# A change to a kernel

A Trainium2 kernel in raw Bass. Each change is traced through the code before it is run; then its result is given, and at the end why.

## The inputs

From the reference program:

~~~python
kernel_name = 'mk_conv_preact_d4_conv_nchw16_r4_758e38'
~~~

The reference program's inputs, by name, type and shape:

~~~text
x: float32 [8, 16, 128, 128]
L0_conv_weights: float32 [16, 16, 3, 3]
L0_conv_biases: float32 [16]
L2_conv_weight: float32 [16, 16, 3, 3]
L3_conv_K: float32 [3, 3, 16, 16]
~~~

## The kernel

This version passes the check below. Parts that the changes do not touch are left out, as marked.

~~~python
import concourse.bass as bass
import numpy as np
from concourse import mybir
from contextlib import ExitStack
B, C, H, W = 8, 16, 128, 128
G = 8
GC = C // G
EPS = 1e-5
TAPS = 3
WIN = 8
OUT_ROWS = WIN - TAPS + 1
NBLK = -(-H // OUT_ROWS)
# ... lines 13 to 15 left out
SPLIT_G = [(0, 4), (4, 4), (8, 4), (12, 4), (16, 4), (20, 2)]
NG = len(SPLIT_G)
WN = TAPS * OP
NMAT = 4
ROUNDS = C // (2 * NMAT)
NCHK = C // NMAT
POWERS = 4
APPLIED = 4
# ... lines 24 to 27 left out
K_HOT = K_TAP + TAPS * OUT_ROWS
# ... lines 29 to 33 left out
def shape_constants():
    c = np.zeros((128, K_ALL), np.float32)
    q = np.arange(128)
    row, ch = q // C, q % C
# ... lines 38 to 49 left out
            res[r * C + k, 1, r - 1, k] = 1.0
    c[:, K_RES:K_RES + WN] = res.reshape(128, WN)
# ... lines 52 to 58 stand in the diff
    c[:, K_EDGE + 1] = row != WIN - 1
    c[:, K_EDGE + 2] = row == 0
    c[:, K_EDGE + 3] = row == WIN - 1
    return c
def at(per, b, n=0):
    return b * per + n
def wait(eng, sem, value):
    if isinstance(value, int) and value <= 0:
        return
    eng.wait_ge(sem, value)
def build(nc, x, w0, b0, w2, w3, consts, y, rows_dram):
    f32, f32r = mybir.dt.float32, mybir.dt.float32r
    ALU, ACT, AX = mybir.AluOpType, mybir.ActivationFunctionType, mybir.AxisListType
    ctx = ExitStack()
    with ctx:
        def sb(name, shape, dt=f32):
            return ctx.enter_context(nc.sbuf_tensor(name, shape, dt))
        def pb(name, shape):
            return ctx.enter_context(nc.psum_tensor(name, shape, f32))
        def sem(name):
            return ctx.enter_context(nc.semaphore(name))
# ... lines 80 to 85 left out
        onehot = cst[:, K_HOT:K_HOT + G]
        edge_keep = cst[:, K_EDGE:K_EDGE + 2]
        edge_drop = cst[:, K_EDGE + 2:K_EDGE + 4]
        ones_mean = sb("ones_mean", [128, 128])
        ones_var = sb("ones_var", [128, 128])
# ... lines 91 to 133 left out
        cA, cC = Conv("A", w0), Conv("C", w2)
        cD = Conv("D", w3, cA.d)
        cA1 = Lodger("A1", cA, cC)
        s_pad = sem("pad_C_ready")
        bias = sb("bias", [OP, 1])
        x1 = sb("x1", [H, C, W])
        x2 = sb("x2", [H, C, W])
# ... lines 141 to 146 stand in the diff
        tC = sb("tC", [128, 6, G])
        pick = sb("pick", [128, 2, G])
        RX, RY, RY2, RZ, RZ2, RC, VT = ([sb(f"{n}{s}", [128, NMAT, 128]) for s in range(2)]
# ... lines 150 to 156 left out
        scl = sb("scl", [128, 4, C])
        conv_ps = [pb(f"conv_ps{i}", [128, 4, W]) for i in range(2)]
        R_ps = [pb(f"R_ps{s}", [128, NMAT, 128]) for s in range(2)]
        V_ps = [pb(f"V_ps{s}", [128, NMAT, 128]) for s in range(2)]
        win_ps = pb("win_ps", [128, 512])
# ... lines 162 to 167 stand in the diff
        sC_bn, sC_sum, sC_ve, sC_sd = (sem(f"rows_C_{n}") for n in ("stat", "sum", "var", "sqrt"))
        s_chainB = sem("chain_B")
# ... lines 170 to 181 left out
        s_Rp = sem("R_product")
        s_Vp = sem("V_product")
        s_R = sem("R_ready")
        s_V = sem("V_ready")
        s_U = sem("U_ready")
        s_half = sem("y_plus_y2_ready")
        s_E = sem("z_plus_z2_ready")
        s_C3 = sem("y_y2_z_ready")
# ... lines 190 to 197 left out
        s_tail = [sem(f"last_win_D{p}_loaded") for p in range(3)]
# ... lines 199 to 201 left out
        def windows_of(groups):
            return sum(SPLIT_G[g][1] for g in groups)
# ... lines 204 to 210 stand in the diff
            second = isinstance(b, int) and b == 1
            win = (cA1 if second else cA).win
            by_sp, by_pool = (s_xsp1, s_xpool1) if second else (s_xsp, cA.s_win)
            if second:
                eng.wait_ge(s_zero, 2)
            else:
                wait(eng, cA.s_dl, at(NG, b - 1, g + 1))
            k0, kn = SPLIT_G[g]
# ... lines 219 to 224 left out
        def store_x1(sp, b):
# ... lines 226 to 228 left out
            for g, (k0, kn) in enumerate(SPLIT_G):
                sp.wait_ge(cA.s_out, at(NG, b, g + 1))
                regular = min(kn, NBLK - 1 - k0)
# ... lines 232 to 238 left out
        def load_x1(sp, b):
            wait(sp, s_keep, at(1, b))
            wait(sp, s_U, at(NCHK, b - 1, 2))
            sp.wait_ge(s_x1d, at(16 * n_x1d, b, 16 * n_x1d))
            for c0 in (0, C // 2):
# ... lines 244 to 249 stand in the diff
            sp.dma_start(rows_dram[1:H + 1, cs, :], x2[:, cs, :]).then_inc(s_xs, 16)
        def store_x2_edges(sp, b):
            sp.wait_ge(s_x2, at(NCHK, b, NCHK))
            sp.dma_start(rows_dram[0:1, :, :], x2[H - 1:H, :, :]).then_inc(s_xs, 16)
            sp.dma_start(rows_dram[H + 1:H + 2, :, :], x2[0:1, :, :]).then_inc(s_xs, 16)
        def load_x2(sp, b, g):
            if g == 0:
                wait(sp, cC.s_dl, at(NG, b))
                if isinstance(b, int) and b == 0:
                    sp.wait_ge(cA.s_dl, 2 * NG)
                sp.wait_ge(s_xs, at(16 * n_xs, b, 16 * n_xs))
            k0, kn = SPLIT_G[g]
            regular = min(kn, NBLK - 1 - k0)
# ... lines 263 to 269 stand in the diff
            sp.wait_ge(cC.s_out, at(NG, b, NG))
            wait(sp, cD.s_dl, at(NG, b))
            o, w, last = cC.out, cD.win, NBLK - 1
            above = window_row(last) - OUT_ROWS * (last - 1)
            below = OUT_ROWS * last - (LAST_ROW + 1)
            sp.dma_start(w[C:C + OP, :, :], o[:, :, :]).then_inc(cD.s_win, 16)
            sp.dma_start(w[0:C, 1:last, :], o[OP - C:OP, 0:last - 1, :]).then_inc(cD.s_win, 16)
            sp.dma_start(w[0:C, last, :], o[above * C:(above + 1) * C, last - 1, :]).then_inc(cD.s_win, 16)
            sp.dma_start(w[(WIN - 1) * C:, 0:last - 1, :], o[0:C, 1:last, :]).then_inc(cD.s_win, 16)
# ... lines 279 to 282 left out
        def windows_from_windows_last(sp):
            o, w, last = cC.out, cD.win, NBLK - 1
# ... lines 285 to 297 left out
        def store_y(sp, b, groups=range(NG), done=None):
# ... lines 299 to 301 left out
            wait(sp, s_ycol, at(1, b, 1))
            if 0 in groups:
                sp.dma_start(rows(H - 1, H), cC.out[OP - C:OP, NBLK - 1, :]).then_inc(s_yrow, 16)
            for g in groups:
                k0, kn = SPLIT_G[g]
                wait(sp, cD.s_out, at(NG, b, g + 1))
                for k in reversed(range(k0, k0 + kn)):
                    if k < NBLK - 1:
                        sp.dma_start(rows(OUT_ROWS * k, OUT_ROWS * (k + 1)), cD.out[:, k, :]).then_inc(done, 16)
# ... lines 311 to 322 stand in the diff
            def __call__(self, ins):
                self.n += 1
                ins.then_inc(self.s, 1)
                self.eng.wait_ge(self.s, at(self.per, self.b, self.n))
# ... lines 327 to 333 stand in the diff
        def shares(dve, link, c, b, main, last):
            rows, j = (OP, 2) if is_tail(c, b) else (128, 0)
            link(dve.tensor_tensor(col(c, PART, rows=rows), last, share[0:rows, j + 1:j + 2], ALU.mult))
            dve.scalar_tensor_tensor(col(c, SUM, rows=rows), main, share[0:rows, j:j + 1],
                                     col(c, PART, rows=rows), ALU.mult, ALU.add).then_inc(c.s_stat, 1)
        def win_stats_1(dve, c, b, *parts):
            n, last = (n_x3 if c is cD else n_x), NBLK // 3
            tail = is_tail(c, b)
            rows, src = (OP, cC.out) if tail else (128, c.win)
            for part in parts:
                turn = b if c is cD or (isinstance(b, int) and b == 0) else b - 1
                if c is cA1 and part < 2:
                    dve.wait_ge(*((s_xsp1, 16 * n_xs_sp), (s_xpool1, 16 * n))[part])
                elif c is cA and part == 0:
# ... lines 348 to 354 stand in the diff
                if part == 2:
                    link = Chain(dve, c.s_chain, NWIN, b)
                    link(dve.bn_stats(c.bn[0:rows, last, :], src[:, NBLK - 1, :]))
# ... lines 358 to 363 stand in the diff
            link = Chain(dve, c.s_chain, NWIN, b, NWIN_1)
            rows = OP if is_tail(c, b) else 128
            dve.wait_ge(c.s_sum, at(2, b, 1))
# ... lines 367 to 390 left out
        def last_window(dve, c):
            return dve.tensor_scalar(c.win[:, NBLK - 1, :], c.win[:, NBLK - 1, :], edge_keep[:, 1:2],
                                     col(c, ADD + 1), ALU.mult, ALU.add)
        def win_stats_3(dve, c, b):
            link = Chain(dve, c.s_chain, NWIN, b, NWIN_1 + NWIN_2)
# ... lines 396 to 402 stand in the diff
            if c is not cA1:
                wait(dve, c.s_acc, at(NG, b))
            if c is cC and isinstance(b, int) and b == 0:
# ... lines 406 to 410 left out
        def low_parts(dve, c, b, g):
            k0, kn = SPLIT_G[g]
            dve.wait_ge(c.s_dh, at(NG, b, g + 1))
            dve.scalar_tensor_tensor(c.d[:, 1, k0:k0 + kn, 1:W + 1], c.win[:, k0:k0 + kn, :], col(c, MEAN),
                                     c.d[:, 0, k0:k0 + kn, 1:W + 1].bitcast(f32),
                                     ALU.subtract, ALU.subtract).then_inc(c.s_dl, 1)
        def high_parts(act, c, b, g):
            k0, kn = SPLIT_G[g]
# ... lines 419 to 429 left out
            if g == 0:
                act.wait_ge(c.s_fix, at(1, b, 1))
                if c is not cA1:
                    wait(act, c.s_acc, at(NG, b))
                if c is cC and isinstance(b, int) and b == 0:
# ... lines 435 to 442 stand in the diff
            rows = OP if is_tail(c, b) else 128
            pe.wait_ge(c.s_stat, at(2, b, 1))
            pe.matmul(win_ps[:, 0:1], same_group[0:rows, :], col(c, SUM, rows=rows), start=True, stop=True)\
                .then_inc(c.s_sum, 1)
        def win_var(pe, c, b):
            rows = OP if is_tail(c, b) else 128
# ... lines 449 to 488 stand in the diff
            if g == 0:
                pe.wait_ge(c.s_w, at(1, b, 1))
            pe.wait_ge(c.s_dl, at(NG, b, g + 1))
            if c is cC:
                pe.wait_ge(s_pad, at(NG, b, g + 1))
            if beside and g < 2:
                pe.wait_ge(s_V0, at(NCHK, b + 1, 2 + g + 1))
            elif g >= 2:
                pe.wait_ge(c.s_out, at(NG, b, g - 1))
            elif prev is not None:
                pe.wait_ge(prev[0].s_out, at(NG, prev[1], NG - 1 + g))
            n = 0
            for dx in range(TAPS):
                for wp, dp in ((0, 0), (0, 1), (1, 0)):
                    ins = pe.matmul(conv_ps[g % 2][0:OP, 0:kn, :], c.w[:, wp, dx * OP:(dx + 1) * OP],
                                    c.d[:, dp, k0:k0 + kn, dx:dx + W], start=n == 0, stop=n == 8)
                    n += 1
            ins.then_inc(c.s_acc, 1)
        def conv_out(act, c, b, g):
            k0, kn = SPLIT_G[g]
# ... lines 509 to 535 left out
        per_R = NCHK * POWERS
# ... lines 537 to 539 left out
        def n_R(r, k, s):
            return 2 * POWERS * r + 2 * k + s + 1
# ... lines 542 to 571 left out
        def pe_norms(pe, b, prev, nxt):
            wait(pe, s_x2, at(NCHK, b))
            for ch in range(NCHK):
                if ch == NCHK - 1:
                    pe_gram(pe, b, 0)
                pe.wait_ge(s_DN, at(NCHK, b, ch + 1))
# ... lines 578 to 583 left out
                    ins = pe.transpose(T_ps[ch][:, m, :], DN[:, NMAT * ch + m, :], ident)
# ... lines 585 to 594 stand in the diff
                    pe.wait_ge(s_abs, at(1, b, 1))
                    pe.transpose(row_ps[0:2 * C, 128:256], sums[:, :, :].rearrange("p a c -> p (a c)"), ident)\
# ... lines 597 to 601 left out
        def products(pe, out, lhsT, rhs, done):
            for m in range(NMAT):
                ins = pe.matmul(out[:, m, :], lhsT[:, m, :], rhs[:, m, :], start=True, stop=True)
            ins.then_inc(done, 1)
        def pe_square(pe, b, r):
# ... lines 607 to 616 stand in the diff
                pe.wait_ge(s_R, at(per_R, b, n_R(r, k - 1, s)))
                products(pe, R_ps[s], (RY, RY, RZ)[k - 1][s], (RY, RY2, RZ)[k - 1][s], s_Rp)
        def pe_apply(pe, b, r, j):
            for s in range(2):
                ch = 2 * r + s
                if j == 1:
                    pe.wait_ge(s_R, at(per_R, b, n_R(r, POWERS - 1, s)))
                else:
                    pe.wait_ge((s_E, s_C3)[j - 2], at(NCHK, b, ch + 1))
                pe.wait_ge(s_V, at(per_V, b, n_V(r, j - 1, s)))
                products(pe, V_ps[s], (RZ2, RX, RC)[j - 1][s], V[ch] if j == 1 else VT[s], s_Vp)
# ... lines 628 to 635 stand in the diff
                    pe_gram(pe, i, j + 1)
# ... lines 637 to 670 stand in the diff
                conv_group(pe, cC, i, g, (cD, i - 1))
            win_mean(pe, cD, i)
            win_var(pe, cD, i)
            for g in range(NG):
                conv_group(pe, cD, i, g, (cC, i))
        def act_sqrt(act, s_ve, s_sd, out, in_, b):
            act.wait_ge(s_ve, at(1, b, 1))
            act.activation(out, in_, ACT.Sqrt).then_inc(s_sd, 1)
        def act_norms(act, b, prev, nxt):
# ... lines 680 to 695 stand in the diff
        def act_U(act, b, ch):
# ... lines 697 to 701 left out
        def act_DN(act, b, ch):
            if ch == 0:
                act.wait_ge(sB_bn, at(2, b, 2))
                wait(act, s_Gr, at(NCHK, b))
            for g in range(ch * NMAT // GC, (ch + 1) * NMAT // GC):
                ins = act.activation(DN[:, GC * g:GC * (g + 1), :], x1[:, GC * g:GC * (g + 1), :], ACT.Identity,
                                     bias=tB[:, 0, g:g + 1], scale=-1.0)
            ins.then_inc(s_DN, 1)
        def win_sqrt(act, c, b):
            act_sqrt(act, c.s_ve, c.s_sd, col(c, SD), col(c, VE), b)
        def keep_x1(act, b):
            wait(act, s_xs, at(16 * n_xs, b))
            c1 = NMAT * NCHK // 2
            act.activation(x2[:, c1:C, :], x1[:, c1:C, :], ACT.Copy).then_inc(s_keep, 1)
        def act_cycle(act, i, prev, nxt, nxt2):
            act_norms(act, i, prev, nxt)
            for k in range(POWERS):
                act_step(act, i, 0, k, 0)
                if k == 0:
                    act_U(act, i, 0)
# ... lines 722 to 761 stand in the diff
                high_parts(act, cC, i, g)
            for g in range(NG):
                conv_out(act, cC, i, g)
            win_sqrt(act, cD, i)
            for g in range(NG):
# ... lines 767 to 775 stand in the diff
                dve.wait_ge(s_DN, at(NCHK, b, ch + 1))
                dve.tensor_reduce(sums[:, 0, NMAT * ch:NMAT * (ch + 1)], DN[:, NMAT * ch:NMAT * (ch + 1), :],
# ... lines 778 to 808 stand in the diff
            if ch >= 2:
                dve.wait_ge(s_Vp, at(per_Vp, b, n_Vp(0, 2, s)))
            for m in range(NMAT):
                ins = dve.scalar_tensor_tensor(RX[s][:, m, :], R_ps[s][:, m, :],
                                               scl[:, 1, NMAT * ch + m:NMAT * ch + m + 1], ident,
                                               ALU.mult, ALU.subtract)
            ins.then_inc(s_R0, 1)
        def dve_step(dve, b, r, j, s):
            ch = 2 * r + s
            dve.wait_ge(s_Vp, at(per_Vp, b, n_Vp(r, j, s)))
            if j == 0:
                dve.wait_ge(s_V0s, at(NCHK, b, ch + 1))
                if ch == 0:
                    dve.wait_ge(s_sc, at(1, b, 1))
                for m in range(NMAT):
                    ins = dve.scalar_tensor_tensor(V[ch][:, m, :], V_ps[s][:, m, :],
                                                   scl[:, 2, NMAT * ch + m:NMAT * ch + m + 1],
                                                   U[ch][:, m, :], ALU.mult, ALU.add)
                ins.then_inc(s_V, 1)
            elif j < APPLIED - 1:
                dve.wait_ge(s_V, at(per_V, b, n_V(r, 0, s)))
                dve.tensor_tensor(VT[s][:, :, :], V_ps[s][:, :, :], V[ch][:, :, :], ALU.add).then_inc(s_V, 1)
            else:
                dve.wait_ge(s_U, at(NCHK, b, ch + 1))
                if ch == 0:
                    wait(dve, s_xs, at(16 * n_xs, b))
# ... lines 835 to 855 stand in the diff
            n = (cA, cC, cD).index(c) * (2 * TAPS - 1) + (2 * dy if dy else 1)
            dve.tensor_tensor(
                tmp if dy else base,
                c.compact[:, dy, :, :].unsqueeze(2).broadcast_to([128, TAPS, OUT_ROWS, C]),
                tap_mask[:, dy, :].unsqueeze(1).unsqueeze(3).broadcast_to([128, TAPS, OUT_ROWS, C]),
                ALU.mult).then_inc(s_toep, 1)
            dve.wait_ge(s_toep, n)
            if dy:
# ... lines 864 to 958 stand in the diff
            for g in range(NG):
# ... lines 960 to 965 left out
        def pool_pads(pool, b, *groups):
            for g in groups:
                k0, kn = SPLIT_G[g]
# ... lines 969 to 972 left out
        def pool_add(pool, b, ch):
# ... lines 974 to 976 left out
            kept = x1 if ch < 2 else x2
# ... lines 978 to 995 stand in the diff
            pool_powers(pool, i, 0)
# ... lines 997 to 1058 left out
        def _(act):
# ... lines 1060 to 1070 left out
            for g in range(3, NG):
                high_parts(act, cA1, 1, g)
# ... lines 1073 to 1092 stand in the diff
            for g in range(NG):
                low_parts(dve, cA1, 1, g)
        @block.vector
        def _(dve):
            for c in (cA, cA1, cD):
                dve.memset(c.win[:, 0, :], 0.0)
                dve.memset(c.win[:, NBLK - 1, :], 0.0).then_inc(s_zero, 1)
            dve.wait_ge(s_cst, 16)
            dve.wait_ge(s_wld, 16)
# ... lines 1102 to 1113 stand in the diff
        def _(pe):
            pe.wait_ge(s_cst, 16)
# ... lines 1116 to 1118 left out
            for g in range(NG):
                conv_group(pe, cA, 0, g, None)
                if g == 2:
                    win_mean(pe, cA1, 1)
                if g == 3:
# ... lines 1124 to 1132 stand in the diff
    import concourse.bacc as bacc
    from concourse.bass_utils import run_bass_kernel_spmd
# ... lines 1135 to 1152 left out
~~~

## The check

Each version is built for the chip and then run in the instruction-level simulator with its race detector on. The run must end, and the outputs must be finite and agree with the reference within bounds. A version can fail by a data race, a semaphore race, a deadlock, NaN or inf, wrong values, a read of memory that it has not written, or a refusal by the build. The simulator fills memory that was never written with NaN and refuses most reads of bytes that still belong to an earlier tile. The race detector takes semaphore waits and drains, with what follows from them, as order. Queue order serves between TensorE's matmuls and transposes, except in the row-tile case below; on another engine it does not order a compute instruction's write after an earlier compute instruction's read, whatever the distance. It also counts as data races, when nothing orders them, two engines on one PSUM bank and 32-partition quadrant, reads included; two matmuls from different row tiles of one tiling mode into one bank and quadrant; and two Pool instructions in which different Q7 cores both read or both write the same 16 partitions, the cores being counted from each operand's start partition. A wait on an engine's compute instruction covers its earlier compute instructions. Most reads of SBUF or PSUM bytes last written under another tensor's name are refused, padding included.

## Change 1, to the kernel above

~~~diff
--- before.py
+++ after.py
@@ -52,7 +52,7 @@
     tap = np.zeros((128, TAPS, OUT_ROWS), np.float32)
     for dy in range(TAPS):
         for r in range(OUT_ROWS):
-            tap[(row == r + dy), dy, r] = 1.0
+            tap[(row == r + dy), dy, r] = 2.0
     c[:, K_TAP:K_TAP + TAPS * OUT_ROWS] = tap.reshape(128, -1)
     c[q, K_HOT + ch // GC] = 1.0
     c[:, K_EDGE + 0] = row != 0
@@ -141,6 +141,7 @@
         DN = sb("DN", [H, C, W])
         st = sb("st", [128, G, 6])
         st_C = sb("st_C", [128, G, 6])
+        dev_C = sb("dev_C", [128, 2, G * 2])
         x1_dram = nc.dram_tensor("x1_dram", (H, C, W), f32, kind="Internal").ap()
         dev = sb("dev", [128, 2, G * 2])
         tB = sb("tB", [128, 6, G])
@@ -162,6 +163,7 @@
         row_ps = pb("row_ps", [128, 512])
         s_xsp = sem("x_loaded_by_sp")
         s_xsp1, s_xpool1 = sem("x_1_loaded_by_sp"), sem("x_1_loaded_by_pool")
+        s_first_C = [sem(f"win_C_group_{g}_loaded") for g in range(2)]
         s_x1d = sem("x1_rows_in_dram")
         s_x1 = sem("x1_rows_loaded")
         sB_bn, sB_sum, sB_ve, sB_sd = (sem(f"rows_B_{n}") for n in ("stat", "sum", "var", "sqrt"))
@@ -204,7 +206,7 @@
         n_xs_sp, n_x = windows_of(SP_X), windows_of(POOL_X)
         n_x1d, n_x1 = NG + 1, 2
         n_xs = NCHK + 2
-        n_x2 = NG + 1
+        n_x2 = NG - 1
         n_x3 = 5
         n_y = NBLK
         def load_x(eng, b, g):
@@ -244,6 +246,8 @@
                 sp.dma_start(x1[:, c0:c0 + C // 2, :], x1_dram[:, c0:c0 + C // 2, :]).then_inc(s_x1, 16)
         def store_x2(sp, b, ch):
             if ch == 0:
+                wait(sp, s_first_C[0], at(16, b))
+                wait(sp, s_first_C[1], at(16, b))
                 wait(sp, cC.s_win, at(16 * n_x2, b))
             sp.wait_ge(s_x2, at(NCHK, b, ch + 1))
             cs = slice(NMAT * ch, NMAT * (ch + 1))
@@ -263,7 +267,8 @@
             def windows(first_row, n):
                 return bass.AP(tensor=rows_dram.tensor, offset=rows_dram.offset + first_row * C * W,
                                ap=[[W, WIN * C], [OUT_ROWS * C * W, n], [1, W]])
-            sp.dma_start(cC.win[:, k0:k0 + regular, :], windows(OUT_ROWS * k0, regular)).then_inc(cC.s_win, 16)
+            sp.dma_start(cC.win[:, k0:k0 + regular, :], windows(OUT_ROWS * k0, regular))\
+                .then_inc(s_first_C[g] if g < 2 else cC.s_win, 16)
             if regular < kn:
                 sp.dma_start(cC.win[:, NBLK - 1:NBLK, :], windows(LAST_ROW + 1, 1)).then_inc(cC.s_win, 16)
         def windows_from_windows(sp, b):
@@ -311,12 +316,10 @@
                     else:
                         first = FULL - (LAST_ROW + 1)
                         sp.dma_start(rows(FULL, H - 1), cD.out[first * C:OP - C, k, :]).then_inc(done, 16)
-        def newton(dve, link, inv, ve, sd, t1, t2):
-            link(dve.reciprocal(t1, sd))
-            link(dve.tensor_tensor(t2, t1, t1, ALU.mult))
-            link(dve.tensor_tensor(t2, t2, ve, ALU.mult))
-            link(dve.tensor_scalar(t2, t2, -0.5, 1.5, ALU.mult, ALU.add))
-            link(dve.tensor_tensor(inv, t1, t2, ALU.mult))
+        def half_rsqrt(dve, link, inv, ve, sd, t):
+            link(dve.reciprocal(t, sd))
+            link(dve.scalar_tensor_tensor(t, ve, t, sd, ALU.mult, ALU.add))
+            link(dve.reciprocal(inv, t))
         class Chain:
             def __init__(self, eng, s, per, b, done=0):
                 self.eng, self.s, self.per, self.b, self.n = eng, s, per, b, done
@@ -327,7 +330,7 @@
         MEAN, NEG, VE, SD, T1, T2, INV, OUTB, DEV, ADD, SPARE, PART, SUM = 0, 1, 2, 3, 4, 5, 6, 7, 8, 10, 12, 13, 14
         def col(c, j, n=1, rows=128):
             return c.col[0:rows, j:j + n]
-        NWIN_1, NWIN_2, NWIN_3 = 3, 8, 5
+        NWIN_1, NWIN_2, NWIN_3 = 3, 8, 3
         NWIN = NWIN_1 + NWIN_2 + NWIN_3 + 2
         def is_tail(c, b):
             return c is cD and isinstance(b, int) and b == B - 1
@@ -348,7 +351,7 @@
                     dve.wait_ge(s_xsp, at(16 * n_xs_sp, turn, 16 * n_xs_sp))
                 elif not tail and c is not cA1 and part == (1 if c is cA else 0):
                     dve.wait_ge(c.s_win, at(16 * n, turn, 16 * n))
-                for j in (range(3), range(3, 6), range(6, last))[part]:
+                for j in (range(3), range(3, 6), range(6, last), ())[part]:
                     if tail:
                         dve.wait_ge(cC.s_out, at(NG, b, (3 * j + 2) // SPLIT_G[0][1] + 1))
                     dve.bn_stats(c.bn[0:rows, j, :], src[:, 3 * j:3 * j + 3, :])
@@ -358,6 +361,8 @@
                     dve.memset(col(c, SPARE), 0.0)
                     dve.bn_aggr(c.mv[0:rows, 0, :], c.bn[0:rows, 0:last, :])
                     link(dve.bn_aggr(c.mv[0:rows, 1, :], c.bn[0:rows, last, :]))
+                if part == 3:
+                    link = Chain(dve, c.s_chain, NWIN, b, NWIN_1 - 1)
                     shares(dve, link, c, b, c.mv[0:rows, 0, 0:1], c.mv[0:rows, 1, 0:1])
                     assert link.n == NWIN_1
         def win_stats_2(dve, c, b):
@@ -396,7 +401,7 @@
             dve.wait_ge(c.s_sum, at(2, b, 2))
             dve.tensor_scalar(col(c, VE), win_ps[:, 1:2], EPS, None, ALU.add).then_inc(c.s_ve, 1)
             dve.wait_ge(c.s_sd, at(1, b, 1))
-            newton(dve, link, col(c, INV), col(c, VE), col(c, SD), col(c, T1), col(c, T2))
+            half_rsqrt(dve, link, col(c, INV), col(c, VE), col(c, SD), col(c, T1))
         def win_weights(dve, c, b):
             conv_weights(dve, Chain(dve, c.s_chain, NWIN, b, NWIN - 2), c, b, col(c, INV))
         def conv_weights(dve, link, c, b, inv):
@@ -435,8 +440,10 @@
                     act.wait_ge(cA.s_acc, 2 * NG)
                 if c is cA:
                     wait(act, cD.s_acc, at(NG, b - 2))
-                if c is cC:
-                    act.wait_ge(c.s_win, at(16 * n_x2, b, 16 * n_x2))
+            if c is cC and g < 2:
+                act.wait_ge(s_first_C[g], at(16, b, 16))
+            if c is cC and g == 2:
+                act.wait_ge(c.s_win, at(16 * n_x2, b, 16 * n_x2))
             act.activation(c.d[:, 0, k0:k0 + kn, 1:W + 1], c.win[:, k0:k0 + kn, :], ACT.Identity,
                            bias=col(c, NEG)).then_inc(c.s_dh, 1)
         def win_mean(pe, c, b):
@@ -449,40 +456,38 @@
             pe.wait_ge(c.s_stat, at(2, b, 2))
             pe.matmul(win_ps[:, 1:2], same_group[0:rows, :], col(c, SUM, rows=rows), start=True, stop=True)\
                 .then_inc(c.s_sum, 1)
-        NROW = 4 + 5
         def row_stats_1(dve, rows, st, s_bn, g0, g1):
             for g in range(g0, g1):
                 ins = dve.bn_stats(st[:, g, :], rows[:, GC * g:GC * (g + 1), :])
             if g1 == G:
                 ins.then_inc(s_bn, 1)
-        def row_stats_2(dve, link, st, s_bn, s_sum, t, b):
+        def row_stats_2(dve, link, st, dev, s_bn, s_sum, t, b):
             mean = t[:, 0, :]
             halves = st[:, :, :].rearrange("p g (a t) -> p (g a) t", t=3)
             dve.wait_ge(s_bn, at(2, b, 1))
             dve.wait_ge(s_sum, at(2, b, 1))
-            link(dve.tensor_reduce(mean, row_ps[:, 0:2 * G].rearrange("p (g a) -> p g a", a=2), AX.X, ALU.add))
+            link(dve.tensor_reduce(mean, row_sums(st)[:, 0:2 * G].rearrange("p (g a) -> p g a", a=2), AX.X, ALU.add))
             d, sq = dev[:, 0, :], dev[:, 1, :]
             link(dve.tensor_tensor(d.rearrange("p (g a) -> p g a", a=2),
                                    halves[:, :, 1].rearrange("p (g a) -> p g a", a=2),
                                    mean.unsqueeze(2).broadcast_to([128, G, 2]), ALU.subtract))
             link(dve.scalar_tensor_tensor(sq, d, float(GC * W // 2), d, ALU.mult, ALU.mult))
             dve.tensor_tensor(sq, sq, halves[:, :, 2], ALU.add).then_inc(s_bn, 1)
-        def row_stats_3(dve, link, s_sum, s_ve, t, b):
-            dve.wait_ge(s_sum, at(2, b, 2))
-            link(dve.tensor_reduce(t[:, 4, :], row_ps[:, 2 * G:4 * G].rearrange("p (g a) -> p g a", a=2),
+        def row_sums(st):
+            return row_ps[:, 0:4 * G] if st is not st_C else row_ps[:, 320:320 + 4 * G]
+        def row_stats_3(dve, link, b):
+            dve.wait_ge(sB_sum, at(2, b, 2))
+            link(dve.tensor_reduce(tB[:, 4, :], row_sums(st)[:, 2 * G:4 * G].rearrange("p (g a) -> p g a", a=2),
                                    AX.X, ALU.add))
-            dve.tensor_scalar(t[:, 2, :], t[:, 4, :], EPS, None, ALU.add).then_inc(s_ve, 1)
-        def row_stats_4(dve, link, s_sd, t, b):
-            dve.wait_ge(s_sd, at(1, b, 1))
-            newton(dve, link, t[:, 1, :], t[:, 2, :], t[:, 3, :], t[:, 4, :], t[:, 5, :])
+            dve.tensor_scalar(tB[:, 2, :], tB[:, 4, :], EPS, None, ALU.add).then_inc(sB_ve, 1)
         def row_mean(pe, st, s_bn, s_sum, b):
             pe.wait_ge(s_bn, at(2, b, 1))
-            pe.matmul(row_ps[:, 0:2 * G], ones_mean[:, :],
+            pe.matmul(row_sums(st)[:, 0:2 * G], ones_mean[:, :],
                       st[:, :, :].rearrange("p g (a t) -> p (g a) t", t=3)[:, :, 1],
                       start=True, stop=True).then_inc(s_sum, 1)
-        def row_var(pe, s_bn, s_sum, b):
+        def row_var(pe, st, dev, s_bn, s_sum, b):
             pe.wait_ge(s_bn, at(2, b, 2))
-            pe.matmul(row_ps[:, 2 * G:4 * G], ones_var[:, :], dev[:, 1, :], start=True, stop=True)\
+            pe.matmul(row_sums(st)[:, 2 * G:4 * G], ones_var[:, :], dev[:, 1, :], start=True, stop=True)\
                 .then_inc(s_sum, 1)
         def conv_group(pe, c, b, g, prev, beside=False):
             k0, kn = SPLIT_G[g]
@@ -585,10 +590,6 @@
                 ins.then_inc(s_T, 1)
             pe_gram(pe, b, 1)
             for g in range(NG):
-                if nxt and prev and g == 1:
-                    win_mean(pe, cA, b + 1)
-                if nxt and prev and g == 5:
-                    win_var(pe, cA, b + 1)
                 if prev:
                     conv_group(pe, cC, b - 1, g, None, True)
                 if g == 2:
@@ -607,10 +608,10 @@
             for s in range(2):
                 ch = 2 * r + s
                 pe.wait_ge(s_R0, at(NCHK, b, ch + 1))
+                products(pe, R_ps[s], RX[s], RX[s], s_Rp)
                 pe.wait_ge(s_V0, at(NCHK, b, ch + 1))
                 if r > 0:
                     pe.wait_ge(s_x2, at(NCHK, b, ch - 1))
-                products(pe, R_ps[s], RX[s], RX[s], s_Rp)
                 products(pe, V_ps[s], RX[s], V[ch], s_Vp)
         def pe_power(pe, b, r, k):
             for s in range(2):
@@ -628,8 +629,13 @@
         def pe_cycle(pe, i, prev, nxt, nxt2):
             pe_norms(pe, i, prev, nxt)
             pe_square(pe, i, 0)
-            for k in range(1, POWERS):
-                pe_power(pe, i, 0, k)
+            if prev and nxt:
+                win_mean(pe, cA, i + 1)
+            pe_power(pe, i, 0, 1)
+            pe_power(pe, i, 0, 2)
+            if prev and nxt:
+                win_var(pe, cA, i + 1)
+            pe_power(pe, i, 0, 3)
             for j in range(1, APPLIED):
                 pe_apply(pe, i, 0, j)
                 if j < 3:
@@ -637,34 +643,37 @@
             for g in range(NG):
                 if prev and nxt:
                     conv_group(pe, cA, i + 1, g, (cC, i - 1))
-                if prev and nxt and g == 2:
+                if prev and nxt and g == 3:
                     win_mean(pe, cD, i - 1)
                 if prev and nxt and g == 4:
                     win_var(pe, cD, i - 1)
             beside = (cA, i + 1) if nxt else (cC, i - 1)
             pe_square(pe, i, 1)
-            for k in range(1, POWERS):
-                pe_power(pe, i, 1, k)
-                if not nxt and k == 1:
-                    win_mean(pe, cD, i - 1)
-                if not nxt and k == 3:
-                    win_var(pe, cD, i - 1)
-            filler = 1 if nxt else 2
-            for j in range(1, APPLIED):
-                pe_apply(pe, i, 1, j)
-                if prev and j == filler:
-                    conv_group(pe, cD, i - 1, 0, beside)
-            if nxt:
-                row_mean(pe, st, sB_bn, sB_sum, i + 1)
-            for g in range(1, NG):
+            if not nxt:
+                win_mean(pe, cD, i - 1)
+            pe_power(pe, i, 1, 1)
+            pe_power(pe, i, 1, 2)
+            if not nxt:
+                win_var(pe, cD, i - 1)
+            pe_power(pe, i, 1, 3)
+            pe_apply(pe, i, 1, 1)
+            if prev and nxt:
+                conv_group(pe, cD, i - 1, 0, beside)
+            pe_apply(pe, i, 1, 2)
+            pe_apply(pe, i, 1, 3)
+            for g in range(1 if nxt else 0, NG):
                 if prev:
                     conv_group(pe, cD, i - 1, g, beside)
-                if nxt and g == 1:
-                    row_var(pe, sB_bn, sB_sum, i + 1)
-                if g == 2:
+                if nxt and g == 2:
+                    row_mean(pe, st, sB_bn, sB_sum, i + 1)
+                if nxt and g == 2 and not prev:
+                    row_var(pe, st, dev, sB_bn, sB_sum, i + 1)
+                if g == (3 if nxt else 2):
                     row_mean(pe, st_C, sC_bn, sC_sum, i)
-                if g == 3:
-                    row_var(pe, sC_bn, sC_sum, i)
+                if nxt and g == 4 and prev:
+                    row_var(pe, st, dev, sB_bn, sB_sum, i + 1)
+                if g == (4 if nxt else 3):
+                    row_var(pe, st_C, dev_C, sC_bn, sC_sum, i)
         def pe_end(pe):
             i = B - 1
             for g in range(NG):
@@ -680,16 +689,15 @@
             for ch in range(NCHK):
                 act.wait_ge(s_T, at(NCHK, b, ch + 1))
                 act.activation(V[ch][:, :, :], T_ps[ch][:, :, :], ACT.Copy).then_inc(s_V0, 1)
+            if isinstance(b, int) and b == 1:
+                high_parts(act, cC, 0, 0)
+                high_parts(act, cC, 0, 1)
             for g in range(NG):
                 if prev and g < 2:
                     high_parts(act, cC, b - 1, 2 + 2 * g)
                     high_parts(act, cC, b - 1, 3 + 2 * g)
                 if prev:
                     conv_out(act, cC, b - 1, g)
-                if nxt and prev and g == 5:
-                    win_sqrt(act, cA, b + 1)
-                if nxt and prev and g >= 3:
-                    high_parts(act, cA, b + 1, g - 3)
         def act_step(act, b, r, k, s):
             act.wait_ge(s_Rp, at(per_R, b, n_R(r, k, s)))
             act.activation((RY, RY2, RZ, RZ2)[k][s][:, :, :], R_ps[s][:, :, :], ACT.Copy).then_inc(s_R, 1)
@@ -722,40 +730,46 @@
                 act_step(act, i, 0, k, 1)
                 if k == 0:
                     act_U(act, i, 1)
-            if nxt and prev:
-                for g in range(3, NG):
+                if prev and nxt and k == 2:
+                    win_sqrt(act, cA, i + 1)
+            if prev and nxt:
+                for g in range(NG):
                     high_parts(act, cA, i + 1, g)
             keep_x1(act, i)
             act_U(act, i, 2)
             act_U(act, i, 3)
-            for g in range(NG):
-                if nxt and prev:
+            if prev and nxt:
+                for g in range(NG):
                     conv_out(act, cA, i + 1, g)
-                if nxt and prev and g >= 3:
-                    high_parts(act, cD, i - 1, g - 3)
-                if nxt and prev and g == 4:
-                    win_sqrt(act, cD, i - 1)
+                    if g == 4:
+                        high_parts(act, cD, i - 1, 0)
+                    if g == 5:
+                        high_parts(act, cD, i - 1, 1)
+                        win_sqrt(act, cD, i - 1)
             for k in range(POWERS):
                 act_step(act, i, 1, k, 0)
                 act_step(act, i, 1, k, 1)
-                if k == 3 and not nxt:
+                if k == 2 and not nxt:
                     win_sqrt(act, cD, i - 1)
-            for g in range(NG):
-                if prev and not (nxt and g < 3):
+            if prev:
+                for g in range(2 if nxt else 0, NG):
                     high_parts(act, cD, i - 1, g)
             for g in range(NG):
                 if prev:
                     conv_out(act, cD, i - 1, g)
-                if nxt and g == 1:
+                if nxt and g == 2:
                     act_DN(act, i + 1, 0)
                     act_DN(act, i + 1, 1)
-                if nxt and g == 2:
+                if nxt and g == 3:
                     act_DN(act, i + 1, 2)
                     act_DN(act, i + 1, 3)
+                if nxt and g == 4:
                     act_sqrt(act, sB_ve, sB_sd, tB[:, 3, :], tB[:, 2, :], i + 1)
-            act_sqrt(act, sC_ve, sC_sd, tC[:, 3, :], tC[:, 2, :], i)
-            high_parts(act, cC, i, 0)
-            high_parts(act, cC, i, 1)
+                if g == (4 if nxt else 3):
+                    act_sqrt(act, sC_ve, sC_sd, col(cC, SD), col(cC, VE), i)
+            if prev:
+                high_parts(act, cC, i, 0)
+                high_parts(act, cC, i, 1)
         def act_end(act):
             i = B - 1
             for g in range(2, NG):
@@ -767,9 +781,9 @@
                 high_parts(act, cD, i, g)
             for g in range(NG):
                 conv_out(act, cD, i, g)
-        NROW_B = NROW + 1
-        perB = NROW_B + 5
-        perRC = NROW + 7
+        NROW_B = 4
+        perB = NROW_B + 8
+        perRC = 14
         def dve_norms(dve, b, prev, nxt):
             link = Chain(dve, s_chainB, perB, b, NROW_B)
             for ch in range(NCHK):
@@ -778,31 +792,37 @@
                                   AX.X, ALU.add, apply_absolute_value=True)
             if prev:
                 low_parts(dve, cC, b - 1, 2)
-                low_parts(dve, cC, b - 1, 3)
             for ch in range(NCHK):
                 dve.wait_ge(s_V0, at(NCHK, b, ch + 1))
                 ins = dve.tensor_reduce(sums[:, 1, NMAT * ch:NMAT * (ch + 1)], V[ch][:, :, :],
                                         AX.X, ALU.add, apply_absolute_value=True)
             ins.then_inc(s_abs, 1)
             if prev:
-                low_parts(dve, cC, b - 1, 4)
-                low_parts(dve, cC, b - 1, 5)
+                low_parts(dve, cC, b - 1, 3)
             dve.wait_ge(s_nT, at(1, b, 1))
             link(dve.tensor_reduce(top[:, :], row_ps[0:2 * C, 128:256], AX.X, ALU.max))
             dve.tensor_scalar(diag[:, :], ident[0:2 * C, 0:2 * C], top[:, :], None, ALU.mult)\
                 .then_inc(s_dg, 1)
-            if nxt and prev:
-                win_stats_2(dve, cA, b + 1)
+            if prev:
+                low_parts(dve, cC, b - 1, 4)
+                low_parts(dve, cC, b - 1, 5)
+                dve_rows_B_end(dve, link, b)
             dve.wait_ge(s_nB, at(1, b, 1))
             link(dve.tensor_copy(norms[:, :], row_ps[:, 256:256 + C]))
             link(dve.tensor_tensor(scl[:, 0, :], norms[:, :], row_ps[:, 256 + C:256 + 2 * C], ALU.mult))
             link(dve.reciprocal(scl[:, 1, :], scl[:, 0, :]))
             dve_R0(dve, b, 0)
-            link(dve.tensor_tensor(scl[:, 2, :].rearrange("p (g a) -> p g a", a=GC),
-                                   scl[:, 1, :].rearrange("p (g a) -> p g a", a=GC),
-                                   tB[:, 4, :].unsqueeze(2).broadcast_to([128, G, GC]), ALU.mult))
+            if not prev:
+                dve_R0(dve, b, 1)
+                dve_rows_B_end(dve, link, b)
+            link(dve.scalar_tensor_tensor(scl[:, 2, :].rearrange("p (g a) -> p g a", a=GC),
+                                          scl[:, 1, :].rearrange("p (g a) -> p g a", a=GC), 0.5,
+                                          tB[:, 4, :].unsqueeze(2).broadcast_to([128, G, GC]),
+                                          ALU.mult, ALU.mult))
             dve.tensor_scalar(scl[:, 3, :], scl[:, 2, :], -1.0, None, ALU.mult).then_inc(s_sc, 1)
-            dve_R0(dve, b, 1)
+            if prev:
+                dve_R0(dve, b, 1)
+            assert link.n == perB, link.n
         def dve_R0(dve, b, ch):
             s = ch % 2
             dve.wait_ge(s_Gr, at(NCHK, b, ch + 1))
@@ -835,21 +855,28 @@
                 dve.tensor_tensor(x2[:, NMAT * ch:NMAT * (ch + 1), :], V_ps[s][:, :, :],
                                   U[ch][:, :, :], ALU.add).then_inc(s_x2, 1)
         def dve_rows_C_mean(dve, link, b):
-            row_stats_2(dve, link, st_C, sC_bn, sC_sum, tC, b)
+            row_stats_2(dve, link, st_C, dev_C, sC_bn, sC_sum, tC, b)
             link(dve.tensor_tensor(pick[:, 0, :], tC[:, 0, :], onehot, ALU.mult))
             link(dve.tensor_reduce(col(cC, MEAN), pick[:, 0, :], AX.X, ALU.add))
             dve.tensor_scalar(col(cC, NEG), col(cC, MEAN), -1.0, None, ALU.mult).then_inc(cC.s_fix, 1)
             link(dve.tensor_copy(col(cC, OUTB), col(cC, MEAN)))
+        def dve_rows_C_var(dve, link, b):
+            dve.wait_ge(sC_sum, at(2, b, 2))
+            link(dve.tensor_reduce(tC[:, 4, :], row_sums(st_C)[:, 2 * G:4 * G].rearrange("p (g a) -> p g a", a=2),
+                                   AX.X, ALU.add))
+            link(dve.tensor_tensor(pick[:, 1, :], tC[:, 4, :], onehot, ALU.mult))
+            link(dve.tensor_reduce(col(cC, T2), pick[:, 1, :], AX.X, ALU.add))
+            dve.tensor_scalar(col(cC, VE), col(cC, T2), EPS, None, ALU.add).then_inc(sC_ve, 1)
         def dve_rows_C_weights(dve, link, b):
-            row_stats_4(dve, link, sC_sd, tC, b)
-            link(dve.tensor_tensor(pick[:, 1, :], tC[:, 1, :], onehot, ALU.mult))
-            link(dve.tensor_reduce(col(cC, INV), pick[:, 1, :], AX.X, ALU.add))
+            dve.wait_ge(sC_sd, at(1, b, 1))
+            half_rsqrt(dve, link, col(cC, INV), col(cC, VE), col(cC, SD), col(cC, T1))
             conv_weights(dve, link, cC, b, col(cC, INV))
             assert link.n == perRC, link.n
         def dve_rows_B_end(dve, link, b):
-            row_stats_4(dve, link, sB_sd, tB, b)
-            link(dve.tensor_tensor(tB[:, 4, :], tB[:, 2, :], tB[:, 1, :], ALU.mult))
-            assert link.n == NROW_B, link.n
+            dve.wait_ge(sB_sd, at(1, b, 1))
+            link(dve.reciprocal(tB[:, 5, :], tB[:, 3, :]))
+            link(dve.tensor_tensor(tB[:, 1, :], tB[:, 2, :], tB[:, 5, :], ALU.mult))
+            link(dve.tensor_tensor(tB[:, 4, :], tB[:, 1, :], tB[:, 3, :], ALU.add))
         def stationary(dve, c, dy):
             base = c.base[:, :].rearrange("p (x r c) -> p x r c", x=TAPS, r=OUT_ROWS)
             tmp = c.scaled[:, :].rearrange("p (x r c) -> p x r c", x=TAPS, r=OUT_ROWS)
@@ -864,95 +891,103 @@
                 dve.tensor_tensor(base, base, tmp, ALU.add).then_inc(s_toep, 1)
                 dve.wait_ge(s_toep, n + 1)
         def dve_cycle(dve, i, prev, nxt, nxt2):
+            middle = prev and nxt
             dve_norms(dve, i, prev, nxt)
-            if nxt and prev:
+            if middle:
+                win_stats_1(dve, cA, i + 1, 2, 3)
+            dve_step(dve, i, 0, 0, 0)
+            if middle:
+                win_stats_2(dve, cA, i + 1)
+            dve_step(dve, i, 0, 0, 1)
+            if middle:
                 win_stats_3(dve, cA, i + 1)
-                win_weights(dve, cA, i + 1)
-                low_parts(dve, cA, i + 1, 0)
-                low_parts(dve, cA, i + 1, 1)
-            dve_step(dve, i, 0, 0, 0)
-            dve_step(dve, i, 0, 0, 1)
-            if nxt and prev:
-                low_parts(dve, cA, i + 1, 2)
-            if not prev:
-                for c in (cC, cD):
-                    for dy in range(TAPS):
-                        stationary(dve, c, dy)
+            if not nxt:
+                win_stats_1(dve, cD, i - 1, 0)
             dve_step(dve, i, 0, 1, 0)
             dve_step(dve, i, 0, 1, 1)
-            if nxt and prev:
-                low_parts(dve, cA, i + 1, 3)
+            if middle:
+                win_weights(dve, cA, i + 1)
+            if not nxt:
+                win_stats_1(dve, cD, i - 1, 1)
             dve_step(dve, i, 0, 2, 0)
             dve_step(dve, i, 0, 2, 1)
-            if nxt and prev:
-                low_parts(dve, cA, i + 1, 4)
-            dve_step(dve, i, 0, 3, 0)
-            dve_step(dve, i, 0, 3, 1)
-            if nxt and prev:
-                low_parts(dve, cA, i + 1, 5)
-                win_stats_1(dve, cD, i - 1, 0, 1, 2)
-            dve_R0(dve, i, 2)
-            dve_R0(dve, i, 3)
-            if prev and nxt:
+            if middle:
+                low_parts(dve, cA, i + 1, 0)
+                dve_step(dve, i, 0, 3, 0)
+                dve_step(dve, i, 0, 3, 1)
+                for g in range(1, NG):
+                    low_parts(dve, cA, i + 1, g)
+                win_stats_1(dve, cD, i - 1, 0, 1, 2, 3)
+                dve_R0(dve, i, 2)
                 win_stats_2(dve, cD, i - 1)
-            if nxt2:
-                win_stats_1(dve, cA, i + 2, 0)
-            if prev and nxt:
+                dve_R0(dve, i, 3)
+                if nxt2:
+                    win_stats_1(dve, cA, i + 2, 0)
                 win_stats_3(dve, cD, i - 1)
                 win_weights(dve, cD, i - 1)
+                low_parts(dve, cD, i - 1, 0)
+            else:
+                dve_R0(dve, i, 2)
+                dve_step(dve, i, 0, 3, 0)
+                dve_R0(dve, i, 3)
+                dve_step(dve, i, 0, 3, 1)
+                if nxt2:
+                    win_stats_1(dve, cA, i + 2, 0)
             if not nxt:
-                win_stats_1(dve, cD, i - 1, 0, 1, 2)
+                win_stats_1(dve, cD, i - 1, 2, 3)
             dve_step(dve, i, 1, 0, 0)
+            if not nxt:
+                win_stats_2(dve, cD, i - 1)
             dve_step(dve, i, 1, 0, 1)
             if not nxt:
-                win_stats_2(dve, cD, i - 1)
                 win_stats_3(dve, cD, i - 1)
                 win_weights(dve, cD, i - 1)
-            if prev:
-                low_parts(dve, cD, i - 1, 0)
             if nxt2:
-                win_stats_1(dve, cA, i + 2, 1, 2)
-            row_stats_1(dve, x2, st_C, sC_bn, 0, G // 2)
+                win_stats_1(dve, cA, i + 2, 1)
+            if nxt:
+                row_stats_1(dve, x2, st_C, sC_bn, 0, G // 2)
             dve_step(dve, i, 1, 1, 0)
             dve_step(dve, i, 1, 1, 1)
-            if prev:
-                low_parts(dve, cD, i - 1, 1)
             if nxt:
                 dve.wait_ge(s_x1, at(16 * n_x1, i + 1, 16 * n_x1))
                 row_stats_1(dve, x1, st, sB_bn, 0, G // 2)
+            else:
+                low_parts(dve, cD, i - 1, 0)
             dve_step(dve, i, 1, 2, 0)
             dve_step(dve, i, 1, 2, 1)
-            if nxt:
-                row_stats_1(dve, x1, st, sB_bn, G // 2, G)
+            if prev:
+                low_parts(dve, cD, i - 1, 1)
             dve_step(dve, i, 1, 3, 0)
             dve_step(dve, i, 1, 3, 1)
+            if prev:
+                low_parts(dve, cD, i - 1, 2)
             if nxt:
                 link_B = Chain(dve, s_chainB, perB, i + 1)
-                row_stats_2(dve, link_B, st, sB_bn, sB_sum, tB, i + 1)
-            if prev:
-                low_parts(dve, cD, i - 1, 2)
-            if nxt:
-                row_stats_3(dve, link_B, sB_sum, sB_ve, tB, i + 1)
+                row_stats_1(dve, x1, st, sB_bn, G // 2, G)
+            if nxt and not prev:
+                row_stats_2(dve, link_B, st, dev, sB_bn, sB_sum, tB, i + 1)
+            if prev:
+                low_parts(dve, cD, i - 1, 3)
             dve.wait_ge(s_x2, at(NCHK, i, NCHK))
-            row_stats_1(dve, x2, st_C, sC_bn, G // 2, G)
-            if prev:
-                low_parts(dve, cD, i - 1, 3)
+            row_stats_1(dve, x2, st_C, sC_bn, G // 2 if nxt else 0, G)
+            if middle:
+                row_stats_2(dve, link_B, st, dev, sB_bn, sB_sum, tB, i + 1)
+            if prev:
+                low_parts(dve, cD, i - 1, 4)
             link = Chain(dve, s_chainC, perRC, i)
             dve_rows_C_mean(dve, link, i)
             if prev:
-                low_parts(dve, cD, i - 1, 4)
-            row_stats_3(dve, link, sC_sum, sC_ve, tC, i)
-            if prev:
                 low_parts(dve, cD, i - 1, 5)
+            if nxt:
+                row_stats_3(dve, link_B, i + 1)
+            dve_rows_C_var(dve, link, i)
             dve_rows_C_weights(dve, link, i)
             low_parts(dve, cC, i, 0)
             low_parts(dve, cC, i, 1)
-            if nxt:
-                dve_rows_B_end(dve, link_B, i + 1)
         def dve_end(dve):
             for g in range(2, NG):
                 low_parts(dve, cC, B - 1, g)
-            win_stats_1(dve, cD, B - 1, 0, 1, 2)
+            win_stats_1(dve, cD, B - 1, 0, 1, 2, 3)
             win_stats_2(dve, cD, B - 1)
             win_stats_3(dve, cD, B - 1)
             win_weights(dve, cD, B - 1)
@@ -978,18 +1013,24 @@
             pool.tensor_tensor(U[ch][:, :, :], V[ch][:, :, :], kept[:, NMAT * ch:NMAT * (ch + 1), :],
                                ALU.add).then_inc(s_U, 1)
         def pool_powers(pool, b, r):
-            for s in range(2):
+            def y_y2(s):
                 pool.wait_ge(s_R, at(per_R, b, n_R(r, 1, s)))
                 pool.tensor_tensor(RC[s][:, :, :], RY[s][:, :, :], RY2[s][:, :, :], ALU.add).then_inc(s_half, 1)
+            def y_y2_z(s):
+                pool.wait_ge(s_R, at(per_R, b, n_R(r, 2, s)))
+                pool.wait_ge(s_half, at(NCHK, b, 2 * r + s + 1))
+                pool.tensor_tensor(RC[s][:, :, :], RC[s][:, :, :], RZ[s][:, :, :], ALU.add).then_inc(s_C3, 1)
+            def z_z2(s):
+                pool.wait_ge(s_R, at(per_R, b, n_R(r, 3, s)))
+                pool.tensor_tensor(RX[s][:, :, :], RZ[s][:, :, :], RZ2[s][:, :, :], ALU.add).then_inc(s_E, 1)
+            y_y2(0)
+            y_y2(1)
+            y_y2_z(0)
+            z_z2(0)
+            z_z2(1)
+            y_y2_z(1)
             pool_add(pool, b, 2 * r)
             pool_add(pool, b, 2 * r + 1)
-            for s in range(2):
-                pool.wait_ge(s_R, at(per_R, b, n_R(r, 3, s)))
-                pool.tensor_tensor(RX[s][:, :, :], RZ[s][:, :, :], RZ2[s][:, :, :], ALU.add).then_inc(s_E, 1)
-            for s in range(2):
-                ch = 2 * r + s
-                pool.wait_ge(s_half, at(NCHK, b, ch + 1))
-                pool.tensor_tensor(RC[s][:, :, :], RC[s][:, :, :], RZ[s][:, :, :], ALU.add).then_inc(s_C3, 1)
         def pool_cycle(pool, i, prev, nxt, nxt2):
             if prev:
                 pool_pads(pool, i - 1, 2, 3, 4, 5)
@@ -1073,20 +1114,22 @@
             for g in range(NG):
                 conv_out(act, cA1, 1, g)
                 if g == 4:
-                    for ch in range(NCHK):
-                        act_DN(act, 0, ch)
-                    act_sqrt(act, sB_ve, sB_sd, tB[:, 3, :], tB[:, 2, :], 0)
+                    act_DN(act, 0, 0)
+                    act_DN(act, 0, 1)
+            act_DN(act, 0, 2)
+            act_DN(act, 0, 3)
+            act_sqrt(act, sB_ve, sB_sd, tB[:, 3, :], tB[:, 2, :], 0)
             cycles(act, act_cycle)
             act_end(act)
         def first_convs(dve):
-            win_stats_1(dve, cA, 0, 0, 1, 2)
+            win_stats_1(dve, cA, 0, 0, 1, 2, 3)
             dve.wait_ge(s_wrest, 16 * 3)
             win_stats_2(dve, cA, 0)
             win_stats_3(dve, cA, 0)
             win_weights(dve, cA, 0)
             for g in range(NG):
                 low_parts(dve, cA, 0, g)
-            win_stats_1(dve, cA1, 1, 0, 1, 2)
+            win_stats_1(dve, cA1, 1, 0, 1, 2, 3)
             win_stats_2(dve, cA1, 1)
             win_stats_3(dve, cA1, 1)
             win_weights(dve, cA1, 1)
@@ -1102,12 +1145,14 @@
             for dy in range(TAPS):
                 stationary(dve, cA, dy)
             first_convs(dve)
+            for c in (cC, cD):
+                for dy in range(TAPS):
+                    stationary(dve, c, dy)
             dve.wait_ge(s_x1, 16 * n_x1)
             row_stats_1(dve, x1, st, sB_bn, 0, G)
             link = Chain(dve, s_chainB, perB, 0)
-            row_stats_2(dve, link, st, sB_bn, sB_sum, tB, 0)
-            row_stats_3(dve, link, sB_sum, sB_ve, tB, 0)
-            dve_rows_B_end(dve, link, 0)
+            row_stats_2(dve, link, st, dev, sB_bn, sB_sum, tB, 0)
+            row_stats_3(dve, link, 0)
             cycles(dve, dve_cycle)
             dve_end(dve)
         @block.tensor
@@ -1124,9 +1169,9 @@
                     win_var(pe, cA1, 1)
             for g in range(NG):
                 conv_group(pe, cA1, 1, g, (cA, 0))
-                if g == 3:
+                if g == 4:
                     row_mean(pe, st, sB_bn, sB_sum, 0)
-            row_var(pe, sB_bn, sB_sum, 0)
+            row_var(pe, st, dev, sB_bn, sB_sum, 0)
             cycles(pe, pe_cycle)
             pe_end(pe)
 def kernel(x, L0_conv_weights, L0_conv_biases, L2_conv_weight, L3_conv_K):
~~~

### Trace

1. Inventory, in diff order.
- `tap` entries 1.0 to 2.0.
- New SBUF `dev_C` [128,2,16], 128 B per partition.
- New semaphores `s_first_C[0..1]`; `n_x2` is NG-1. `store_x2`, `load_x2` and `high_parts` use them.
- `newton` becomes `half_rsqrt`. `NWIN_3` is 3, and `win_stats_1` gains part 3 (`shares`).
- `row_stats_2`, `row_mean` and `row_var` use `row_sums`: columns 0:32 of `row_ps` for `st`, 320:352 for `st_C`.
- `row_stats_3` is B only, `row_stats_4` is gone, and `dve_rows_C_var` is new.
- PE: `win_mean`/`win_var` of cA, cD move, `pe_square` is reordered, and the row matmuls move in the conv cD loop.
- ACT: sqrt, `high_parts` and `act_DN` move. cC uses `col(cC, SD)`.
- DVE: `dve_norms`, `dve_cycle` and the chain counts change. cC/cD `stationary` moves to the prologue.
- Pool: the order in `pool_powers` changes.

2. Does the factor 2 balance? `half_rsqrt` gives t = 1/sd, then ve*t + sd ≈ 2sd, then inv = 1/(2sd). The doubled `tap_mask` enters each stationary through `tap_mask[:, dy, :]`, so the weight times inv is 1/sd again. For B, `tB[:, 4, :]` = ve/sd + sd ≈ 2sd, and `scl[:, 2, :]` multiplies by 0.5. The values balance.

3. Chain counts.
- B: `row_stats_2` 3, `row_stats_3` 1, so `NROW_B` = 4. `dve_norms` then links top 1, `dve_rows_B_end` 3, norms, scl0, scl1, scl2, which is 8. perB = 12 matches the assert in both branches.
- C: 3 + 3 in the mean, 3 in var, 3 in `half_rsqrt`, and 2 in `conv_weights` (old 16 = 3+3+1+5+2+2). The total 14 matches perRC.
- Window: part 2 links 2, and part 3 starts at `NWIN_1 - 1` = 2 and ends at 3. `NWIN_3` = 3 is the new sequence's length.

4. Is part 3 always run? Prologue calls pass 0,1,2,3. cA i+2 takes part 0 and part 1 in cycle i, then `win_stats_1(dve, cA, i + 1, 2, 3)` in the next. cD takes all four in a middle cycle, split 0 / 1 / 2,3 in the last. Each `s_stat` increment is present.

5. `load_x2` counts: groups 0 and 1 increment their own semaphore by 16. Groups 2..5 give 4 DMAs, plus 1 extra for the last window, so 5 = NG-1. `store_x2` waits for all three. `high_parts` for g 0, 1 waits for its own group, and g == 2 waits for the rest. Groups 3 to 5 follow g == 2 on ACT, so this closes.

6. Could the prologue or cycle 0 stop? PE does conv cA1 g 4, then `row_mean`, while ACT's `act_DN(0, 0)` follows `conv_out` 4 and needs sB_bn 2. DVE gives that after `sB_sum` 1. PE's conv 4 needs `s_out` for groups 0 to 2 only, so no circle forms. At the end of cycle 0 DVE waits for `s_dh` of cC 0, which ACT gives in `act_norms(1)` after the V0 copies. Those need `s_T`, whose printed input `s_DN` for b = 1 ACT already gave in cycle 0. Other waits around the transposes are left out.

7. Middle cycle, first half. PE runs square, `win_mean` cA (DVE parts 2,3 precede `dve_step` 0), power 1, power 2, then `win_var` (DVE `win_stats_2` precedes the second step). ACT's `win_sqrt` follows its k == 2 steps, and `win_stats_3` on DVE follows the step that only needs the square's V product. No circle appears. PE's `win_mean` cD after conv cA 3 needs cD's part 3, which follows DVE's low parts of cA. Those depend on ACT's `high_parts`, all issued before `conv_out`. That also closes.

8. Pool: `s_half`, `s_C3` and `s_E` each still rise in the order s = 0, 1. `y_y2_z` gained a wait for `s_R` at k = 2. `z_z2` waits k = 3, beyond PE's use of RX in the square: PE's in-order power 3 products follow the square's V products, and `s_R` for k = 3 follows from those. The writes are ordered.

9. Bank of `row_ps`: `pb("row_ps", [128, 512])` in fp32 is 2048 B, exactly one bank. `row_sums` puts B at columns 0:32 and C at 320:352, still the same bank and all four quadrants. The Trainium skill's PSUM page says that a collision goes by bank and quadrant, not by address. Does each DVE read of `row_ps` have PE's neighbouring writes ordered around it?

10. Cycle 0 (nxt, no prev): at g == 2 PE issues `row_mean` B and `row_var` B, the latter waiting sB_bn 2. DVE's B mean reduce comes before that increment through its link. `row_mean` C follows on PE, after the read. At g == 4 comes `row_var` C, waiting sC_bn 2, which follows the C mean reduce. Yet DVE's `row_stats_3(link_B, 1)` comes after sC_bn 2 is given in `dve_rows_C_mean`. It reads `row_ps[:, 16:32]` while PE may write `row_ps[:, 336:352]`. PE waits only `s_bn >= at(2, 0, 2)`, and DVE waits only `sB_sum` 2, already met by `row_var` B. Nothing orders this pair.

11. Can an ACT or other path order it? Without prev, PE has no conv cD groups in cycle 0, so between `row_mean` C and `row_var` C there is only the wait for sC_bn. `row_var` C does not wait for `sB_ve`, and DVE waits for `sC_sum` 2 only in `dve_rows_C_var`, after the B reduce. PE's matmul is released by the last instruction of `row_stats_2`. The B reduce comes just after the pick, reduce, NEG and copy instructions, so the two remain unordered on every schedule.

12. Middle cycle, i = 1. DVE: `row_stats_1(dve, x2, ...)` gives sC_bn 2i+1, then `row_stats_2` for B reads `row_ps[:, 0:16]` after `sB_sum`. PE: `row_mean` B after conv 2, then conv cD 3 (needs low part 3, earlier on DVE, and `s_out` of groups 0 and 1), then `row_mean` C with the wait sC_bn 2i+1. That matmul writes columns 320:336 with no wait on the B reduce. This is a second unordered pair.

13. Likewise `row_var` B at g == 4 waits sB_bn 2 and low part 4, both before DVE's C mean reduce of 320:336, whose only wait is `sC_sum` 1. A third pair. In the old order B's statistics were finished by `row_stats_3` before the x2 half that gives sC_bn; the diff interleaves them.

14. Remaining: `dev` and `dev_C` are separate, so the two variance matmuls do not clobber each other's operands. `tC[:, 4, :]`, `col(cC, T2)` and `pick[:, 1, :]` are written before their linked reads. `dve_norms` reads `row_ps` after `s_nT`/`s_nB`, and `sC_sum` 2 was waited for earlier.

15. Weighing: arithmetic, chain counts and DMA counts hold, and no wait cycle shows in the printed lines. The unordered PE write and DVE read in the single bank of `row_ps`, first in cycle 0 (`row_var` C against `row_stats_3` B) and again in each middle cycle, should be reported as a PSUM bank race.

Verdict before the run: it fails with a data race (chance of passing: 6 in 100).

### Result

The version failed with a data race.

~~~text
PsumBankConflict: PSUM bank conflict (core 0): DVE READ(row_ps) and the earlier PE WRITE(row_ps) both use PSUM bank 7, partitions 0-31, and nothing orders them: the earlier instruction is PE instruction #280 and engine DVE is only synchronized with PE instructions through #279.
Prior Instruction I-4423 :  PE Matmult wait:S[rows_C_stat]>=2 out=[dt.float32@row_ps_set+336:[[512, 128], [1, 16]]] in=[dt.float32@dev_C_set+16:[[32, 128], [1, 16]], dt.float32@ones_var_set:[[128, 128], [1, 128]]] start_tensor_calc=True stop_tensor_calc=True tile_size=(128, 128) tile_position=(0, 0)  update:S[rows_C_sum]++1
Current Instruction I-2458 : DVE TensorReduce wait:S[rows_B_sum]>=4 out=[dt.float32@tB_set+32:[[48, 128], [1, 8]]] in=[dt.float32@row_ps_set+16:[[512, 128], [2, 8], [1, 2]]] op=AluOpType.add axis=AxisListType.X  update:S[chain_B]++1
~~~

## Trying a fix

Step 10 found it: PE #280, I-4423, is `row_var` C writing `row_ps` from 336; I-2458 is `row_stats_3` for B reading from 16 after `rows_B_sum` >= 4, which covers PE only through #279. Steps 12 and 13 name the middle-cycle pairs, mended too.

~~~diff
--- before.py
+++ after.py
@@ -667,10 +667,8 @@
                 if nxt and g == 2:
                     row_mean(pe, st, sB_bn, sB_sum, i + 1)
-                if nxt and g == 2 and not prev:
+                if nxt and g == (3 if prev else 2):
                     row_var(pe, st, dev, sB_bn, sB_sum, i + 1)
                 if g == (3 if nxt else 2):
                     row_mean(pe, st_C, sC_bn, sC_sum, i)
-                if nxt and g == 4 and prev:
-                    row_var(pe, st, dev, sB_bn, sB_sum, i + 1)
                 if g == (4 if nxt else 3):
                     row_var(pe, st_C, dev_C, sC_bn, sC_sum, i)
@@ -979,7 +977,7 @@
             if prev:
                 low_parts(dve, cD, i - 1, 5)
+            dve_rows_C_var(dve, link, i)
             if nxt:
                 row_stats_3(dve, link_B, i + 1)
-            dve_rows_C_var(dve, link, i)
             dve_rows_C_weights(dve, link, i)
             low_parts(dve, cC, i, 0)
~~~

PE now always writes B mean, B variance, C mean, C variance. `sB_bn` puts B's mean read before the second, `sC_sum` 1 puts C's mean read after the third, `sC_bn` 2 holds the fourth back, and `sC_sum` 2 precedes both variance reads. No count changes. ACT's B square root now waits on C's variance too, without a circle in the printed waits. A fault in later cycles, hidden so far, is the main risk. Chance of passing: 72 in 100.

The patched version passed the check.

The run confirms the order in the simulator; the patched version was not run on a chip. No hunk was tested alone. The patch cures the fault by holding B's variance reduce until `row_var` of C is done; a wait for `sC_sum` 2 before `row_stats_3` would also serve there.

"which covers PE only through #279" misreads the message: the bound is DVE's, which had also waited for `sC_sum` 1. "always" fails in the last cycle, without B matmuls.

## Why change 1 failed

The Trainium skill's PSUM page asks for engines to be kept apart by bank and quadrant, not by address, so disjoint columns give no protection. The old kernel finished B's `row_stats_3` before the second `row_stats_1` half on `x2`, whose `sC_bn` increment lets PE start C's matmuls.

On a chip an overlap raises `PSUM_COLLISION` and can corrupt the read; whether these two overlap in time was not run.

The trace in hindsight. Steps 10 and 11 decided it and hold.

Step 13 says "whose only wait is `sC_sum` 1". `row_stats_2` waits twice, first `dve.wait_ge(s_bn, at(2, b, 1))` and then for the sum. The extra wait, on DVE's own increment, does not order PE's `row_var` of B, so the third pair stands.

Step 7 speaks of "the step that only needs the square's V product". At `j == 0` `dve_step` also does `dve.wait_ge(s_V0s, at(NCHK, b, ch + 1))`. The lines that raise `s_V0s` are left out, so the printed lines alone do not rule out a circle there.

The pairs of steps 12 and 13 follow from the code, but the message does not name them. In the patched version `row_var` of B precedes `row_mean` of C on PE, which orders both. Step 6 leaves some transpose waits open because their lines are left out; the patched version ran to its end. It keeps the arithmetic and chain counts of steps 2 and 3.

To carry over. When a change moves accesses of two engines to one PSUM bank, such as two interleaved statistics chains, pair every access of one engine with every access of the other in the same bank and quadrant, reads included. Find the wait or drain, with what follows from it, that orders each pair; disjoint columns do not help.
